# A change to a kernel

A Trainium2 kernel in Tile. Each change is traced through the code before it is run; then its result is given, and at the end why.

## The inputs

From the reference program:

~~~python
kernel_name = 'mk_gnn_resnorm_d1_gnn_r16_0762b3'
~~~

The reference program's inputs, by name, type and shape:

~~~text
x: float32 [512, 768]
src: int32 [16896]
dst: int32 [16896]
L0_gnn_W1: float32 [768, 6144]
L0_gnn_a_src1: float32 [8, 768]
L0_gnn_a_dst1: float32 [8, 768]
L0_gnn_b1: float32 [6144]
L0_gnn_W2: float32 [6144, 768]
L0_gnn_a_src2: float32 [1, 768]
L0_gnn_a_dst2: float32 [1, 768]
L0_gnn_b2: float32 [768]
~~~

## The kernel

This version passes the check below. Lines that stand in the diff are not repeated here, as marked.

~~~python
from contextlib import ExitStack
import concourse.bass as bass
import concourse.tile as tile
from concourse import mybir
from concourse._compat import with_exitstack
from concourse.masks import make_identity
F32 = mybir.dt.float32
F16 = mybir.dt.float16
BF16 = mybir.dt.bfloat16
I32 = mybir.dt.int32
AF = mybir.ActivationFunctionType
ALU = mybir.AluOpType
AX = mybir.AxisListType
NEG_SLOPE = 0.2
EPS_DEN = 1e-16
EPS_LN = 1e-5
NO_EDGE = -1e30
@with_exitstack
def kernel_body(
    ctx: ExitStack,
    tc: tile.TileContext,
    x: bass.AP,
    src: bass.AP,
    dst: bass.AP,
    w1: bass.AP,
    a_src1: bass.AP,
    a_dst1: bass.AP,
    b1: bass.AP,
    w2: bass.AP,
    a_src2: bass.AP,
    a_dst2: bass.AP,
    b2: bass.AP,
    out: bass.AP,
):
    nc = tc.nc
    P = 128
    N, D = x.shape
    H = a_src1.shape[0]
    E = src.shape[0]
    NT = N // P
    DC = D // P
    HALF = D // 2
    EC = E // P
    EH = EC // 2
    HK = DC // 2
    HN = N // 2
    L, R = slice(0, HALF), slice(HALF, D)
    assert N == NT * P and NT == 4 and D == DC * P and E == EC * P and EC == 2 * EH and EH <= P
    assert N <= 512 and HALF <= 512 and DC == 2 * HK
    const = ctx.enter_context(tc.tile_pool(name="const", bufs=1))
    keep = ctx.enter_context(tc.tile_pool(name="keep", bufs=1))
# ... lines 52 to 64 stand in the diff
        t_ = hpool.tile([P, NT, D], F32, name="hs")
        for t in range(NT):
            nc.sync.dma_start(t_[:, t, :], x[t * P:(t + 1) * P, :])
        return t_
    W1, W2, A = {}, {}, {}
    def load_w(W, h, slot, m):
        W[h] = []
        for r in range(2):
            w = wpool.tile([P, HK, D], F32, name=f"{slot}{r}")
            for k in range(r * HK, (r + 1) * HK):
                nc.sync.dma_start(w[:, k - r * HK, :], m[k * P:(k + 1) * P, :])
            W[h].append(w)
        t1 = wpool.tile([P, HK, HALF], F32, name=f"{slot}t1")
        upper = m[:HK * P, :].rearrange("(k p) d -> p k d", p=P)
        nc.sync.dma_start(t1, upper[:, :, L])
        nc.gpsimd.dma_start(t1, upper[:, :, R], accum_op=ALU.add)
        W[h].append(t1)
        def rest():
            nc.gpsimd.dma_start(W[h][0][:, :, R], m[HK * P:, R].rearrange("(k p) d -> p k d", p=P),
                                accum_op=ALU.add)
        return rest
    def load_w1(h, slot="w1"):
        return load_w(W1, h, slot, w1[:, h * D:(h + 1) * D])
    def load_w2(h, slot="w2"):
        return load_w(W2, h, slot, w2[h * D:(h + 1) * D, :])
# ... lines 90 to 96 stand in the diff
    W1[0] = [wpool.tile([P, HK, D], F32, name=f"w1{r}") for r in range(2)]
    for tiles, cols in (((2,), L), ((3,), R), ((0, 1), None)):
        for t in tiles:
            nc.scalar.dma_start(x_sb[:, t, :], x[t * P:(t + 1) * P, :])
        if cols is not None:
# ... lines 102 to 115 stand in the diff
    make_identity(nc, ident)
    eps_ln = const.tile([P, 1], F32, name="eps_ln")
    nc.vector.memset(eps_ln, EPS_LN)
    ones = const.tile([P, 1], F32, name="ones")
    nc.vector.memset(ones, 1.0)
    picks = const.tile([P, 2], F32, name="picks")
    for j in range(2):
        nc.vector.tensor_reduce(picks[:, j:j + 1], ident.rearrange("p (j k) -> p k j", k=32)[:, j, :], axis=AX.X,
# ... lines 124 to 132 stand in the diff
            nc.tensor.transpose(psi[:, (2 * j + r) * EH:(2 * j + r + 1) * EH], idx_f[:, j, r, :],
                                ident[:EH, :EH])
    nc.vector.tensor_copy(idx, psi[:, :2 * EC].rearrange("p (j c) -> p j c", j=2))
# ... lines 136 to 142 stand in the diff
            runs.append([c, c])
# ... lines 144 to 152 stand in the diff
                                   accum_out=stray)
    pst = tr.tile([P, 512], F32, name="tr")
    nc.tensor.matmul(pst[:1, :1], stray, ones, start=True, stop=True)
    flag = const.tile([1, 1], I32, name="flag")
    nc.vector.tensor_copy(flag, pst[:1, :1])
    cnt = keep.tile([P, NT, N], F32, name="cnt")
    absent = keep.tile([P, NT, N], BF16, name="absent")
    xT = keep.tile([P, DC, N], F32, name="xT")
    xS = keep.tile([P, 3, HK, HN], F32, name="xS")
    scr = keep.tile([P, D], BF16, name="scr")
    V = keep.tile([P, DC, 2], F32, name="V")
    al2 = keep.tile([P, 2, NT], F32, name="al2")
    own2 = keep.tile([P, NT], F32, name="own2")
    def left(aT, s):
        a11, a12 = aT[:, :HK, :HN], aT[:, HK:, :HN]
        a21, a22 = aT[:, :HK, HN:], aT[:, HK:, HN:]
        tt = nc.vector.tensor_tensor
        return dict(P1=a11, P2=a12, P3=s[:, 2], P4=a22, P5=s[:, 0], P6=s[:, 1], P7=a21), [
            lambda: tt(s[:, 0], a21, a22, op=ALU.subtract),
            lambda: tt(s[:, 1], s[:, 0], a11, op=ALU.subtract),
            lambda: tt(a21, a11, a21, op=ALU.subtract),
            lambda: tt(s[:, 2], a12, s[:, 1], op=ALU.add),
        ]
    def right(W_, slot):
        lo, hi, t1 = W_
        b11, t3, b21, b22 = lo[:, :, L], lo[:, :, R], hi[:, :, L], hi[:, :, R]
        t2, t4 = (wpool.tile([P, HK, HALF], F32, name=f"{slot}t{j}") for j in (2, 4))
        tt = nc.vector.tensor_tensor
        return dict(P1=b11, P2=b21, P3=b22, P4=t4, P5=t1, P6=t2, P7=t3), [
            lambda: tt(t2, t1, b22, op=ALU.add),
            lambda: tt(t4, t2, b21, op=ALU.add),
        ]
    def product(ps, A_, B_, p, i, start):
        for k in range(HK):
            nc.tensor.matmul(ps[:, :HALF], A_[p][:, k, i * P:(i + 1) * P], B_[p][:, k, :],
                             start=start and k == 0, stop=k == HK - 1, skip_group_check=True)
    HS, AL, BC = {}, {}, {}
    def new_alpha(h):
        AL[h] = (small.tile([P, NT], F32, name="al_s"), small.tile([P, NT], F32, name="al_d"))
    def logits(h, feats, t):
        for al, a, sign in zip(AL[h], A[h], (1.0, -1.0)):
            nc.vector.scalar_tensor_tensor(scr, feats[:, t, :], sign, a, op0=ALU.mult,
                                           op1=ALU.mult, accum_out=al[:, t:t + 1])
    def projection(h, XA, B_):
        HS[h] = hs = hpool.tile([P, NT, D], F32, name="hs")
        new_alpha(h)
        bank = {}
        tt = nc.vector.tensor_tensor
        def pair(p, i, start, empty):
            def multiply():
                if start:
                    bank[i] = mm.tile([P, 512], F32, name="mm")
                product(bank[i], XA, B_, p, i, start)
            return multiply, lambda: empty(i, bank[i][:, :HALF])
        steps = [
            ("P1", True, lambda i, ps: nc.scalar.copy(hs[:, 2 + i, L], ps)),
            ("P2", False, lambda i, ps: nc.scalar.copy(hs[:, i, L], ps)),
            ("P6", True, lambda i, ps: tt(hs[:, i, R], hs[:, 2 + i, L], ps, op=ALU.add)),
            ("P7", True, lambda i, ps: tt(hs[:, 2 + i, R], hs[:, i, R], ps, op=ALU.add)),
            ("P4", False, lambda i, ps: tt(hs[:, 2 + i, L], hs[:, i, R], ps, op=ALU.add)),
            ("P5", True, lambda i, ps: tt(hs[:, 2 + i, R], ps, hs[:, 2 + i, R], op=ALU.subtract)),
            ("P3", False, lambda i, ps: tt(hs[:, i, R], ps, hs[:, i, R], op=ALU.subtract)),
        ]
        return [pair(p, i, start, empty) for p, start, empty in steps for i in range(2)]
    def second(h, A_, B_):
        bank = {}
        def pair(p, i, start, acc, new):
            def multiply():
                if start:
                    bank[i] = mm.tile([P, 512], F32, name="mm")
                product(bank[i], A_, B_, p, i, start)
            def empty():
                a, ps = acc(i), bank[i][:, :HALF]
                if new and (h == 0 or h == H - 1 and p == "P1"):
                    nc.vector.tensor_scalar(a, ps, -1.0 if p == "P7" else 1.0, None, op0=ALU.mult)
                else:
                    nc.vector.tensor_tensor(a, a, ps, op=ALU.subtract if p == "P7" else ALU.add)
            return multiply, empty
        steps = [
            ("P1", True, lambda i: u2[:, i, :], True),
            ("P2", False, lambda i: h2[:, i, L], True),
            ("P6", True, lambda i: u2[:, i, :], False),
            ("P7", True, lambda i: h2[:, 2 + i, R], True),
            ("P4", False, lambda i: h2[:, 2 + i, L], True),
            ("P5", True, lambda i: h2[:, 2 + i, R], False),
# ... lines 238 to 243 stand in the diff
            for j, k in enumerate(ks):
                nc.tensor.transpose(ps[:, j * P:(j + 1) * P], x_sb[:, t, k * P:(k + 1) * P], ident)
            nc.scalar.copy(xT[:, ks.start:ks.stop, t * P:(t + 1) * P],
                           ps[:, :len(ks) * P].rearrange("p (k n) -> p k n", n=P))
    b1T = const.tile([P, H * DC], F32, name="b1T")
    nb1T = const.tile([P, H * DC], F32, name="nb1T")
    def counted(t, ps):
        nc.scalar.copy(cnt[:, t, :], ps[:, :N])
        nc.scalar.activation(absent[:, t, :], ps[:, :N], AF.Relu, bias=far, scale=NO_EDGE)
    def whole_projection(h):
        HS[h] = hs = hpool.tile([P, NT, D], F32, name="hs")
        new_alpha(h)
        bank = {}
        def step(t, cols, r):
            def multiply():
                if r == 0:
                    bank[t, cols.start] = mm.tile([P, 512], F32, name="mm")
                ps = bank[t, cols.start][:, :HALF]
                for k in range(HK):
                    nc.tensor.matmul(ps, xT[:, r * HK + k, t * P:(t + 1) * P], W1[h][r][:, k, cols],
                                     start=r == 0 and k == 0, stop=r == 1 and k == HK - 1)
                if r == 1:
                    nc.scalar.copy(hs[:, t, cols], ps)
# ... lines 267 to 273 stand in the diff
            nc.tensor.transpose(BC[h][:, t * P:(t + 1) * P],
                                AL[h][0][:, t:t + 1].to_broadcast([P, P]), ident)
    def lift(h, t):
        q = qpool.tile([P, N], F32, name="q")
# ... lines 278 to 380 stand in the diff
    def rank(q, t):
        nmax = small.tile([P, 1], F32, name="nmax")
        nc.vector.tensor_tensor_reduce(out=q, in0=q, in1=absent[:, t, :], scale=1.0, scalar=-NO_EDGE,
                                       op0=ALU.add, op1=ALU.min, accum_out=nmax)
        nc.scalar.activation(q, q, AF.Exp, bias=nmax, scale=-1.0)
        return q
    def weigh(q, t, scale=True):
        den = small.tile([P, 1], F32, name="den")
        nc.vector.scalar_tensor_tensor(q, q, 1.0, cnt[:, t, :], op0=ALU.mult, op1=ALU.mult,
                                       accum_out=den)
        rden = small.tile([P, 1], F32, name="rden")
        nc.vector.tensor_scalar(rden, den, EPS_DEN, None, op0=ALU.add)
        nc.vector.reciprocal(rden, rden)
        if scale:
            nc.vector.tensor_scalar(q, q, rden, None, op0=ALU.mult)
        return rden
    def turn(q, t):
        ps = tr.tile([P, 512], F32, name="tr")
# ... lines 399 to 416 stand in the diff
        pairs[n][0]()
        if n > 4:
            pairs[n - 1][1]()
# ... lines 420 to 459 stand in the diff
        spread(h + 1)
        pairs[2][0]()
        gsums[2]()
        pairs[3][0]()
        gsums[3]()
        pairs[2][1]()
        pairs[3][1]()
        q = []
        for n in range(2, 7):
            for m, _ in pairs[2 * n:2 * n + 2]:
                m()
            if n < 6:
                q.append(scores(h + 1, n - 2))
            if n > 2:
                weigh(q[n - 3], n - 3)
            for _, e in pairs[2 * n:2 * n + 2]:
                e()
        if h + 2 < H:
            load_w2(h + 1)()
        if h + 2 < H:
            B_, sums = right(W1[h + 2], "w1")
            pairs = projection(h + 2, XA, B_)
            B2, sums2 = right(W2[h + 1], "w2")
            for n in range(14):
# ... lines 484 to 493 stand in the diff
        else:
# ... lines 495 to 508 stand in the diff
        finish.append(aggregate(H - 1, c))
# ... lines 510 to 516 stand in the diff
            sums2.pop(0)()
    rows = tr.tile([P, 512], F32, name="tr")
    nc.vector.memset(rows, 0.0)
    def add_rows(lhsT, rhs, j, cols, start, stop):
        nc.tensor.matmul(rows[32 * j:32 * j + 2, cols], lhsT, rhs, start=start, stop=stop,
                         tile_position=(0, 32 * j), skip_group_check=True)
    every = slice(0, N)
    pairs = second(H - 1, GA, B2)
    pairs[0][0]()
    for c in range(4):
        add_rows(V[:, c, :], gT[:, c, :], c, every, True, c == 3)
    pairs[1][0]()
    pairs[0][1]()
    finish.pop(0)()
    for c in (4, 5):
# ... lines 532 to 538 stand in the diff
    pairs[1][1]()
    pairs[2][0]()
    BC[H] = bc.tile([P, 512], F32, name="bc")
    nc.tensor.matmul(BC[H][:, :N], picks[:, 0:1].to_broadcast([P, P]), row2, start=True, stop=True)
    own = tr.tile([P, 512], F32, name="tr")
    for t in range(NT):
        nc.tensor.matmul(own[:, t:t + 1], row2[:, t * P:(t + 1) * P], picks[:, 1:2], start=True, stop=True)
    gsums[2]()
    pairs[3][0]()
    gsums[3]()
    nc.vector.tensor_copy(own2, own[:, :NT])
    AL[H] = (None, own2)
    pairs[2][1]()
    pairs[3][1]()
    q, rden = [], []
    for n in range(2, 7):
        for m, _ in pairs[2 * n:2 * n + 2]:
# ... lines 556 to 571 stand in the diff
        for g, cols in enumerate((L, R)):
            ps = mm.tile([P, 512], F32, name="mm")
            for s in (2, 3, 0, 1):
                nc.tensor.matmul(ps[:, :HALF], PT[:, s, t * P:(t + 1) * P], h2[:, s, cols],
                                 start=(s == 2), stop=(s == 1))
            if t == g == 0:
                turn(q[3], 3)
# ... lines 579 to 584 stand in the diff
        nc.scalar.activation(rstd, mv[:, 1:2], AF.Sqrt, bias=eps_ln)
        nc.vector.reciprocal(rstd, rstd)
        nc.vector.tensor_scalar(y[:, t, :], y[:, t, :], mv[:, 0:1], rstd, op0=ALU.subtract, op1=ALU.mult)
        nc.sync.dma_start(out[t * P:(t + 1) * P, :], y[:, t, :])
_INS = ['x', 'src', 'dst', 'L0_gnn_W1', 'L0_gnn_a_src1', 'L0_gnn_a_dst1', 'L0_gnn_b1',
        'L0_gnn_W2', 'L0_gnn_a_src2', 'L0_gnn_a_dst2', 'L0_gnn_b2']
_OUTS = [((512, 768), 'float32')]
def kernel(**inputs):
    import numpy as _np
    import concourse.bacc as _bacc
    import concourse.tile as _tile
    from concourse import mybir as _mybir
    from concourse.bass_utils import run_bass_kernel_spmd as _run
    nc = _bacc.Bacc("TRN2", target_bir_lowering=False, num_devices=1)
    arrays, args = {}, []
    for name in _INS:
        a = _np.ascontiguousarray(inputs[name])
        arrays[f"in_{name}_dram"] = a
        args.append(nc.dram_tensor(f"in_{name}_dram", a.shape, _mybir.dt.from_np(a.dtype), kind="ExternalInput").ap())
    for i, (shape, dtype) in enumerate(_OUTS):
        dt = _mybir.dt.from_np(_np.dtype(dtype))
        args.append(nc.dram_tensor(f"out_{i}_dram", shape, dt, kind="ExternalOutput").ap())
    with _tile.TileContext(nc) as tc:
        kernel_body(tc, *args)
    r = _run(nc, [arrays], core_ids=[0])
    got = tuple(r.results[0][f"out_{i}_dram"] for i in range(len(_OUTS)))
    return got[0]
~~~

## The check

Each version is built for the chip and then run in the instruction-level simulator with its race detector on. The run must end, and the outputs must be finite and agree with the reference within bounds. A version can fail by a data race, a semaphore race, a deadlock, NaN or inf, wrong values, a read of memory that it has not written, or a refusal by the build. The simulator fills memory that was never written with NaN and refuses most reads of bytes that still belong to an earlier tile. Tile gives a tile its slot at its first write; tiles of one tag take their slots in the order in which the code first writes them, while other ready work may be reordered; a deadlock over slots is found when the kernel is built. The race detector takes semaphore waits and drains, with what follows from them, as order. Queue order serves between TensorE's matmuls and transposes, except in the row-tile case below; on another engine it does not order a compute instruction's write after an earlier compute instruction's read, whatever the distance. It also counts as data races, when nothing orders them, two engines on one PSUM bank and 32-partition quadrant, reads included; two matmuls from different row tiles of one tiling mode into one bank and quadrant; and two Pool instructions in which different Q7 cores both read or both write the same 16 partitions, the cores being counted from each operand's start partition. A wait on an engine's compute instruction covers its earlier compute instructions. Most reads of SBUF or PSUM bytes last written under another tensor's name are refused, padding included.

## Change 1, to the kernel above

~~~diff
--- before.py
+++ after.py
@@ -52,13 +52,16 @@
     wpool = ctx.enter_context(tc.tile_pool(name="weights", bufs=1))
     hpool = ctx.enter_context(tc.tile_pool(name="hpool", bufs=2))
     small = ctx.enter_context(tc.tile_pool(name="small", bufs=4))
+    qpool = ctx.enter_context(tc.tile_pool(name="qpool", bufs=4))
+    counting = ExitStack()
+    ohp = counting.enter_context(tc.tile_pool(name="onehot", bufs=1))
     mm = ctx.enter_context(tc.tile_pool(name="mm", bufs=5, space=bass.MemoryType.PSUM))
     tr = ctx.enter_context(tc.tile_pool(name="tr", bufs=2, space=bass.MemoryType.PSUM))
     bc = ctx.enter_context(tc.tile_pool(name="bc", bufs=1, space=bass.MemoryType.PSUM))
     ctx.enter_context(tc.manual_schedule())
     def row_bcast(ap_row):
         return bass.AP(tensor=ap_row.tensor, offset=ap_row.offset, ap=[[0, P], [1, D]])
-    idx_i = const.tile([EH, 2, 2, P], I32, name="idx_i")
+    idx_i = ohp.tile([EH, 2, 2, P], I32, name="idx_i")
     for j, v in enumerate((dst, src)):
         nc.sync.dma_start(idx_i[:, j], v.rearrange("(r c p) -> c r p", p=P, c=EH))
     def load_x():
@@ -90,7 +93,7 @@
     def load_a(h, a_s, a_d):
         A[h] = []
         for name, a in (("a_s", a_s), ("a_d", a_d)):
-            v = wpool.tile([P, D], F32, name=name, bufs=2)
+            v = wpool.tile([P, D], F32, name=name)
             nc.sync.dma_start(v, row_bcast(a))
             A[h].append(v)
     x_sb = hpool.tile([P, NT, D], F32, name="hs")
@@ -102,14 +105,10 @@
             for r in range(2):
                 nc.sync.dma_start(W1[0][r][:, :, cols],
                                   w1[r * HK * P:(r + 1) * HK * P, cols].rearrange("(k p) d -> p k d", p=P))
-    b1_rows = const.tile([H * DC, P], F32, name="b1_rows")
+    b1_rows = ohp.tile([H * DC, P], F32, name="b1_rows")
     nc.sync.dma_start(b1_rows, b1.rearrange("(j p) -> j p", p=P))
-    load_w1(1, "w2")()
     load_a(0, a_src1[0], a_dst1[0])
-    load_a(1, a_src1[1], a_dst1[1])
-    b2_bc = const.tile([P, D], F32, name="b2_bc")
-    nc.sync.dma_start(b2_bc, row_bcast(b2))
-    nodes = const.tile([P, N], F16, name="nodes")
+    nodes = ohp.tile([P, N], F16, name="nodes")
     nc.gpsimd.iota(nodes, pattern=[[1, N]], base=0, channel_multiplier=0,
                    allow_small_or_imprecise_dtypes=True)
     ident = const.tile([P, P], F32, name="ident")
@@ -124,9 +123,9 @@
                                 op=ALU.add)
     far = const.tile([P, 1], F32, name="far")
     nc.vector.memset(far, -NO_EDGE)
-    idx_f = const.tile([EH, 2, 2, P], F32, name="idx_f")
+    idx_f = ohp.tile([EH, 2, 2, P], F32, name="idx_f")
     nc.vector.tensor_copy(idx_f, idx_i)
-    idx = const.tile([P, 2, EC], F32, name="idx")
+    idx = ohp.tile([P, 2, EC], F32, name="idx")
     psi = tr.tile([P, 512], F32, name="tr")
     for j in range(2):
         for r in range(2):
@@ -136,7 +135,7 @@
     B = 32
     W = 2 * B
     first = [min(max(round(((c + 0.5) * P * N / E) / B - 1), 0), N // B - 2) for c in range(EC)]
-    base = const.tile([P, EC], F32, name="base")
+    base = ohp.tile([P, EC], F32, name="base")
     runs = []
     for c in range(EC):
         if not runs or first[c] != first[runs[-1][0]]:
@@ -144,9 +143,9 @@
         runs[-1][1] = c + 1
     for lo, hi in runs:
         nc.gpsimd.memset(base[:, lo:hi], float(first[lo] * B))
-    rel = const.tile([P, EC], F16, name="rel")
+    rel = ohp.tile([P, EC], F16, name="rel")
     nc.vector.tensor_tensor(rel, idx[:, 0, :], base, op=ALU.subtract)
-    below = const.tile([P, EC], F16, name="below")
+    below = ohp.tile([P, EC], F16, name="below")
     nc.vector.tensor_scalar(below, rel, 0.0, None, op0=ALU.is_lt)
     stray = const.tile([P, 1], F32, name="stray")
     nc.vector.scalar_tensor_tensor(below, rel, float(W), below, op0=ALU.is_ge, op1=ALU.add,
@@ -238,6 +237,7 @@
             ("P3", False, lambda i: h2[:, i, R], True),
         ]
         return [pair(p, i, *rest) for p, *rest in steps for i in range(2)]
+    load_w1(1, "w2")()
     def turn_x(t):
         for ks in (range(4), range(4, DC)):
             ps = mm.tile([P, 512], F32, name="mm")
@@ -267,7 +267,6 @@
             return multiply
         groups = ((2, L), (3, L), (2, R), (3, R), (0, L), (0, R), (1, L), (1, R))
         return [step(t, cols, r) for t, cols in groups for r in range(2)]
-    qpool = ctx.enter_context(tc.tile_pool(name="qpool", bufs=4))
     def spread(h):
         BC[h] = bc.tile([P, 512], F32, name="bc")
         for t in range(NT):
@@ -278,103 +277,104 @@
         nc.scalar.activation(q, BC[h][:, :N], AF.Identity, bias=AL[h][1][:, t:t + 1], scale=-1.0)
         nc.vector.scalar_tensor_tensor(q, q, NEG_SLOPE, q, op0=ALU.mult, op1=ALU.min)
         return q
-    with tc.tile_pool(name="onehot", bufs=4) as ohp:
-        order = []
-        for g in range(NT):
-            rs = [list(range(lo, hi)) for lo, hi in runs if lo * NT // EC == g]
-            while any(rs):
-                order.append([r.pop(0) for r in rs if r])
-        hits = {}
-        for c in range(EC):
-            for k in range(2):
-                hits[first[c] + k] = hits.get(first[c] + k, 0) + 1
-        todo = dict(hits)
-        cps, done = {}, 0
-        od = ohp.tile([P, EC, W], BF16, name="odw", bufs=1)
-        def destinations(lo, hi):
-            hi = min(hi, EC)
-            nc.vector.tensor_tensor(od[:, lo:hi, :],
-                                    rel[:, lo:hi].unsqueeze(2).to_broadcast([P, hi - lo, W]),
-                                    nodes[:, :W].unsqueeze(1).to_broadcast([P, hi - lo, W]),
-                                    op=ALU.is_equal)
-        def sources(wave):
-            hot = {}
+    order = []
+    for g in range(NT):
+        rs = [list(range(lo, hi)) for lo, hi in runs if lo * NT // EC == g]
+        while any(rs):
+            order.append([r.pop(0) for r in rs if r])
+    hits = {}
+    for c in range(EC):
+        for k in range(2):
+            hits[first[c] + k] = hits.get(first[c] + k, 0) + 1
+    todo = dict(hits)
+    cps, done = {}, 0
+    od = ohp.tile([P, EC, W], BF16, name="odw", bufs=1)
+    def destinations(lo, hi):
+        hi = min(hi, EC)
+        nc.vector.tensor_tensor(od[:, lo:hi, :],
+                                rel[:, lo:hi].unsqueeze(2).to_broadcast([P, hi - lo, W]),
+                                nodes[:, :W].unsqueeze(1).to_broadcast([P, hi - lo, W]),
+                                op=ALU.is_equal)
+    def sources(wave):
+        hot = {}
+        for c in wave:
+            hot[c] = ohp.tile([P, N], BF16, name="os", bufs=28)
+            nc.vector.tensor_scalar(hot[c], nodes, idx[:, 1, c:c + 1], None, op0=ALU.is_equal)
+        return hot
+    def count(wave, hot):
+        nonlocal done
+        for k in range(2):
             for c in wave:
-                hot[c] = ohp.tile([P, N], BF16, name="os", bufs=28)
-                nc.vector.tensor_scalar(hot[c], nodes, idx[:, 1, c:c + 1], None, op0=ALU.is_equal)
-            return hot
-        def count(wave, hot):
-            nonlocal done
-            for k in range(2):
-                for c in wave:
-                    b = first[c] + k
-                    t, r = b * B // P, b * B % P
-                    if t not in cps:
-                        cps[t] = tr.tile([P, 512], F32, name="tr")
-                    nc.tensor.matmul(cps[t][r:r + B, :N], od[:, c, k * B:(k + 1) * B], hot[c],
-                                     start=todo[b] == hits[b], stop=todo[b] == 1,
-                                     tile_position=(0, r), skip_group_check=True)
-                    todo[b] -= 1
-            while done < NT and all(todo[b] == 0 for b in range(done * P // B, (done + 1) * P // B)):
-                counted(done, cps[done])
-                done += 1
-        XA, xsums = left(xT, xS)
-        B1, tsums = right(W1[1], "w2")
-        items = whole_projection(0)
-        turns = {0: 2, 2: 3, 6: 0, 10: 1}
-        wholes = len(items)
-        extra = {2: xsums[:1], 3: tsums[:1], 4: [*tsums[1:], lambda: logits(0, HS[0], 2)],
-                 5: [xsums[1], lambda: logits(0, HS[0], 3)], 6: [*xsums[2:], lambda: logits(0, HS[0], 0)],
-                 7: [lambda: logits(0, HS[0], 1)]}
-        BW = 4
-        batches = [order[i:i + BW] for i in range(0, len(order), BW)]
-        pos, ready, quarter = 0, 0, EC // NT
-        for n, batch in enumerate(batches):
-            while ready <= max(c for wave in batch for c in wave):
-                destinations(ready, ready + quarter)
-                ready += quarter
-            hot = [sources(wave) for wave in batch]
-            for f in extra.pop(n, []):
-                f()
-            want = min(2 + ((n + 1) * (wholes + 4) * BW + len(order) - 1) // len(order), wholes + 4)
-            while pos < want:
-                if pos == wholes:
-                    pairs = projection(1, XA, B1)
-                    items += [lambda p=p: (p[0](), p[1]()) for p in pairs[:4]]
-                if pos in turns:
-                    turn_x(turns[pos])
-                items[pos]()
-                pos += 1
-            if n == 2:
-                psb = mm.tile([P, 512], F32, name="mm")
-                nc.tensor.transpose(psb[:, :H * DC], b1_rows, ident[:H * DC, :H * DC])
-                nc.scalar.copy(b1T, psb[:, :H * DC])
-                nc.scalar.activation(nb1T, psb[:, :H * DC], AF.Copy, scale=-1.0)
-            if n + 1 == len(batches):
-                spread(0)
-                q = [lift(0, t) for t in range(NT)]
-            if n == 1:
-                again = nc.values_load(flag[:1, :1], min_val=0, max_val=E)
-            for wave, h_ in zip(batch, hot):
-                count(wave, h_)
-        assert not extra and pos == len(items) and done == NT
-        with tc.If(again != 0):
-            for t in range(NT):
-                ps = mm.tile([P, 512], F32, name="mm")
-                for c in range(EC):
-                    o1 = ohp.tile([P, P], BF16, name="od")
-                    o2 = ohp.tile([P, N], BF16, name="os", bufs=28)
-                    nc.vector.tensor_scalar(o1, nodes[:, t * P:(t + 1) * P], idx[:, 0, c:c + 1], None,
-                                            op0=ALU.is_equal)
-                    nc.vector.tensor_scalar(o2, nodes, idx[:, 1, c:c + 1], None, op0=ALU.is_equal)
-                    nc.tensor.matmul(ps[:, :N], o1, o2, start=c == 0, stop=c == EC - 1)
-                counted(t, ps)
+                b = first[c] + k
+                t, r = b * B // P, b * B % P
+                if t not in cps:
+                    cps[t] = tr.tile([P, 512], F32, name="tr")
+                nc.tensor.matmul(cps[t][r:r + B, :N], od[:, c, k * B:(k + 1) * B], hot[c],
+                                 start=todo[b] == hits[b], stop=todo[b] == 1,
+                                 tile_position=(0, r), skip_group_check=True)
+                todo[b] -= 1
+        while done < NT and all(todo[b] == 0 for b in range(done * P // B, (done + 1) * P // B)):
+            counted(done, cps[done])
+            done += 1
+    XA, xsums = left(xT, xS)
+    B1, tsums = right(W1[1], "w2")
+    items = whole_projection(0)
+    turns = {0: 2, 2: 3, 6: 0, 10: 1}
+    wholes = len(items)
+    extra = {2: xsums[:1], 3: tsums[:1], 4: [*tsums[1:], lambda: logits(0, HS[0], 2)],
+             5: [xsums[1], lambda: logits(0, HS[0], 3)], 6: [*xsums[2:], lambda: logits(0, HS[0], 0)],
+             7: [lambda: logits(0, HS[0], 1)]}
+    BW = 4
+    batches = [order[i:i + BW] for i in range(0, len(order), BW)]
+    pos, ready, quarter = 0, 0, EC // NT
+    for n, batch in enumerate(batches):
+        while ready <= max(c for wave in batch for c in wave):
+            destinations(ready, ready + quarter)
+            ready += quarter
+        hot = [sources(wave) for wave in batch]
+        for f in extra.pop(n, []):
+            f()
+        want = min(2 + ((n + 1) * (wholes + 4) * BW + len(order) - 1) // len(order), wholes + 4)
+        while pos < want:
+            if pos == wholes:
+                pairs = projection(1, XA, B1)
+                items += [lambda p=p: (p[0](), p[1]()) for p in pairs[:4]]
+            if pos in turns:
+                turn_x(turns[pos])
+            items[pos]()
+            pos += 1
+        if n == 2:
+            psb = mm.tile([P, 512], F32, name="mm")
+            nc.tensor.transpose(psb[:, :H * DC], b1_rows, ident[:H * DC, :H * DC])
+            nc.scalar.copy(b1T, psb[:, :H * DC])
+            nc.scalar.activation(nb1T, psb[:, :H * DC], AF.Copy, scale=-1.0)
+        if n + 1 == len(batches):
+            spread(0)
+            q = [lift(0, t) for t in range(NT)]
+        if n == 1:
+            again = nc.values_load(flag[:1, :1], min_val=0, max_val=E)
+        for wave, h_ in zip(batch, hot):
+            count(wave, h_)
+    assert not extra and pos == len(items) and done == NT
+    with tc.If(again != 0):
+        for t in range(NT):
+            ps = mm.tile([P, 512], F32, name="mm")
+            for c in range(EC):
+                o1 = ohp.tile([P, P], BF16, name="od", bufs=4)
+                o2 = ohp.tile([P, N], BF16, name="os", bufs=28)
+                nc.vector.tensor_scalar(o1, nodes[:, t * P:(t + 1) * P], idx[:, 0, c:c + 1], None,
+                                        op0=ALU.is_equal)
+                nc.vector.tensor_scalar(o2, nodes, idx[:, 1, c:c + 1], None, op0=ALU.is_equal)
+                nc.tensor.matmul(ps[:, :N], o1, o2, start=c == 0, stop=c == EC - 1)
+            counted(t, ps)
+    counting.close()
     late = ctx.enter_context(tc.tile_pool(name="late", bufs=1))
     h2 = late.tile([P, NT, D], F32, name="h2")
     u2 = late.tile([P, 2, HALF], F32, name="u2")
     gT = late.tile([P, DC, N], F32, name="gT")
     gS = late.tile([P, 3, HK, HN], F32, name="gS")
     PT = late.tile([P, NT, N], F32, name="PT")
+    pS = late.tile([P, 3, 2, HN], F32, name="pS")
     work = ctx.enter_context(tc.tile_pool(name="work", bufs=2))
     def scores(h, t):
         return rank(lift(h, t), t)
@@ -399,18 +399,97 @@
         for s in range(NT):
             nc.tensor.transpose(ps[:, s * P:(s + 1) * P], q[:, s * P:(s + 1) * P], ident)
         nc.scalar.copy(PT[:, :, t * P:(t + 1) * P], ps[:, :N].rearrange("p (s d) -> p s d", d=P))
+    def elu(h, c, z, cols, name, spare=None):
+        j = h * DC + c
+        n = z.shape[-1]
+        neg = work.tile([P, n], F32, name=f"n{name}")
+        pos = work.tile([P, n], F32, name=f"z{name}") if spare is None else spare
+        nc.scalar.activation(neg, z, AF.Relu, bias=nb1T[:, j:j + 1], scale=-1.0)
+        nc.scalar.activation(pos, z, AF.Relu, bias=b1T[:, j:j + 1])
+        nc.scalar.activation(neg, neg, AF.Exp, scale=-1.0)
+        return lambda: nc.vector.scalar_tensor_tensor(gT[:, c, cols], neg, -1.0, pos, op0=ALU.add, op1=ALU.add)
     def aggregate(h, c):
         ps = mm.tile([P, 512], F32, name="mm")
         for s in range(NT):
             nc.tensor.matmul(ps[:, :N], HS[h][:, s, c * P:(c + 1) * P], PT[:, s, :],
                              start=(s == 0), stop=(s == NT - 1))
-        j = h * DC + c
-        neg = work.tile([P, N], F32, name="neg")
-        pos = work.tile([P, N], F32, name="pos")
-        nc.scalar.activation(neg, ps[:, :N], AF.Relu, bias=nb1T[:, j:j + 1], scale=-1.0)
-        nc.scalar.activation(pos, ps[:, :N], AF.Relu, bias=b1T[:, j:j + 1])
-        nc.scalar.activation(neg, neg, AF.Exp, scale=-1.0)
-        return lambda: nc.vector.scalar_tensor_tensor(gT[:, c, :], neg, -1.0, pos, op0=ALU.add, op1=ALU.add)
+        return elu(h, c, ps[:, :N], slice(0, N), "r")
+    near, far_ = slice(0, HN), slice(HN, N)
+    def left_sums(h):
+        hs = HS[h]
+        a11, a12, a21, a22 = hs[:, :2, L], hs[:, 2:, L], hs[:, :2, R], hs[:, 2:, R]
+        s1, s2, s4 = (gS.rearrange("p a k n -> p a (k n)")[:, j, :].rearrange("p (k n) -> p k n", k=2)
+                      for j in range(3))
+        tt = nc.vector.tensor_tensor
+        return dict(P1=a11, P2=a12, P3=s4, P4=a22, P5=s1, P6=s2, P7=a21), [
+            lambda: tt(s1, a21, a22, op=ALU.subtract),
+            lambda: tt(s2, s1, a11, op=ALU.subtract),
+            lambda: tt(a21, a11, a21, op=ALU.subtract),
+            lambda: tt(s4, a12, s2, op=ALU.add),
+        ]
+    def right_sums():
+        b11, b12, b21, b22 = PT[:, :2, near], PT[:, :2, far_], PT[:, 2:, near], PT[:, 2:, far_]
+        t1, t2, t4 = pS[:, 0], pS[:, 1], pS[:, 2]
+        tt = nc.vector.tensor_tensor
+        return dict(P1=b11, P2=b21, P3=b22, P4=t4, P5=t1, P6=t2, P7=b12), [
+            lambda: tt(t1, b11, b12, op=ALU.add),
+            lambda: tt(t2, t1, b22, op=ALU.add),
+            lambda: tt(b12, b12, b22, op=ALU.add),
+            lambda: tt(t4, t2, b21, op=ALU.add),
+        ]
+    def mixed(h, A_, B_, between):
+        tt = nc.vector.tensor_tensor
+        bank, u, w, zr = {}, {}, {}, {}
+        finish = []
+        def part(c, j, p, start):
+            ps = bank[c][j // 2][:, j % 2 * HN:(j % 2 + 1) * HN]
+            for k in range(2):
+                nc.tensor.matmul(ps, A_[p][:, k, c * P:(c + 1) * P], B_[p][:, k, :], start=start and k == 0,
+                                 stop=k == 1, skip_group_check=True)
+            return ps
+        def products1(c):
+            bank[c] = [mm.tile([P, 512], F32, name="mm") for _ in range(2)]
+            u[c] = work.tile([P, HN], F32, name="u")
+            nc.scalar.copy(u[c], part(c, 0, "P1", True))
+            return part(c, 1, "P6", True), part(c, 2, "P7", True), part(c, 3, "P5", True)
+        def combine1(c, p6, p7, p5):
+            w[c] = work.tile([P, HN], F32, name="w")
+            zr[c] = work.tile([P, N], F32, name="zr")
+            tt(u[c], u[c], p6, op=ALU.add)
+            tt(w[c], u[c], p7, op=ALU.add)
+            tt(zr[c][:, far_], p5, w[c], op=ALU.subtract)
+        def products2(c):
+            return part(c, 0, "P2", False), part(c, 2, "P4", False), part(c, 3, "P3", False)
+        def combine2(c, p4, p3):
+            tt(zr[c][:, near], w[c], p4, op=ALU.add)
+            tt(u[c], p3, u[c], op=ALU.subtract)
+        def rest(c):
+            return [elu(h, HK + c, zr[c], slice(0, N), "r", spare=zr[c]), elu(h, c, u[c], far_, "l", spare=u[c])]
+        combine1(0, *products1(0))
+        combine1(1, *products1(1))
+        between[0]()
+        p2, *ps = products2(0)
+        finish = [elu(h, 0, p2, near, "l")]
+        combine2(0, *ps)
+        finish += rest(0)
+        ps = products1(2)
+        for f in finish:
+            f()
+        combine1(2, *ps)
+        between[1]()
+        p2, *ps = products2(1)
+        finish = [elu(h, 1, p2, near, "l")]
+        combine2(1, *ps)
+        finish += rest(1)
+        p2, *ps = products2(2)
+        finish[0]()
+        finish[1]()
+        last_ = [elu(h, 2, p2, near, "l")]
+        combine2(2, *ps)
+        finish[2]()
+        last_ += rest(2)
+        return last_
+    load_a(1, a_src1[1], a_dst1[1])
     for t in range(NT):
         rank(q[t], t)
     for n in range(4, 14):
@@ -420,40 +499,53 @@
         if n in (5, 7, 8, 9):
             t = (5, 7, 8, 9).index(n)
             weigh(q[t], t)
+        if n == 7:
+            AA, sums = left_sums(0)
+            for f in sums[:2]:
+                f()
         if 8 <= n < 12:
             turn(q[n - 8], n - 8)
+        if n == 10:
+            for f in sums[2:]:
+                f()
         if n > 11:
             logits(1, HS[1], n - 10)
     pairs[13][1]()
+    BB, sums = right_sums()
+    for f in sums:
+        f()
     load_w2(0)()
     B2, pending = right(W2[0], "w2")
     for h in range(H - 1):
         if h + 2 < H:
             load_w1(h + 2)()
-            load_a(h + 2, a_src1[h + 2], a_dst1[h + 2])
         else:
             last_sum = load_w2(H - 1, "w1")
-            load_a(H, a_src2[0], a_dst2[0])
+            A[H] = []
+            for j, a in ((2, a_src2[0]), (4, a_dst2[0])):
+                v = wpool.tile([P, HK, HALF], F32, name=f"w1t{j}").rearrange("p k n -> p (k n)")[:, :D]
+                nc.sync.dma_start(v, row_bcast(a))
+                A[H].append(v)
         GA, gsums = left(gT, gS)
-        finish = []
-        for c in range(DC):
-            finish.append(aggregate(h, c))
-            if c:
-                finish.pop(0)()
-            if c in (0, 2 if h + 2 < H else 1):
-                logits(h + 1, HS[h + 1], c // 2 if h + 2 < H else c)
-            if h + 2 == H and c > 1:
-                for k in ((0, 1), (2,), (3,), (4, 5))[c - 2]:
+        def rows(t):
+            logits(h + 1, HS[h + 1], t)
+            for f in pending:
+                f()
+            pending.clear()
+            if h + 2 == H:
+                for k in range(t * HK, (t + 1) * HK):
                     for v, a, sign in zip(range(2), A[H], (1.0, -1.0)):
                         nc.vector.scalar_tensor_tensor(scr, W2[H - 1][k // HK][:, k % HK, :], sign, a, op0=ALU.mult,
                                                        op1=ALU.mult, accum_out=V[:, k, v:v + 1])
-            if c > 1 and pending:
-                pending.pop(0)()
+        finish = mixed(h, AA, BB, [lambda: rows(0), lambda: rows(1)])
+        if h + 2 < H:
+            load_a(h + 2, a_src1[h + 2], a_dst1[h + 2])
         pairs = second(h, GA, B2)
         for m, _ in pairs[:2]:
             m()
         pairs[0][1]()
-        finish.pop(0)()
+        for f in finish:
+            f()
         gsums[0]()
         gsums[1]()
         pairs[1][1]()
@@ -484,10 +576,18 @@
                 pairs[n][0]()
                 if n < 2:
                     sums[n]()
+                if n == 1:
+                    AA, sums3 = left_sums(h + 1)
                 pairs[n][1]()
-                if n in (1, 3, 5, 7):
-                    turn(q[n // 2], n // 2)
-                if n in (8, 10):
+                if n < 4:
+                    turn(q[n], n)
+                if 1 <= n < 5:
+                    sums3.pop(0)()
+                if n == 5:
+                    BB, sums3 = right_sums()
+                if 5 <= n < 9:
+                    sums3.pop(0)()
+                if n in (9, 10):
                     sums2.pop(0)()
                 if n in (11, 13):
                     logits(h + 2, HS[h + 2], 2 + (n - 11) // 2)
@@ -495,14 +595,16 @@
             for t in range(NT):
                 turn(q[t], t)
             last_sum()
-            B2, sums2 = right(W2[H - 1], "w1")
+            B2, sums2 = right(W2[H - 1], "w2")
     xr = load_x()
+    b2_bc = wpool.tile([P, HK, D], F32, name="w20")[:, 0, :]
+    nc.sync.dma_start(b2_bc, row_bcast(b2))
     AL[H] = (al2[:, 0, :], al2[:, 1, :])
     GA, gsums = left(gT, gS)
     finish = []
     parts = [(h2[:, 2 + i, L], i, ALU.add) for i in range(2)] + [
         (h2[:, j + i, R], i, ALU.subtract) for j in (2, 0) for i in range(2)]
-    def fold():
+    def fold(parts):
         for part, i, op in parts:
             nc.vector.tensor_tensor(part, part, u2[:, i, :], op=op)
     for c in range(DC):
@@ -510,7 +612,7 @@
         if c:
             finish.pop(0)()
         if c == 0:
-            fold()
+            fold(parts)
         elif c < 5:
             logits(H, h2, c - 1)
         if c in (2, 4):
@@ -532,7 +634,7 @@
         add_rows(V[:, c, :], gT[:, c, :], c - 4, every, False, True)
     for t in range(NT):
         add_rows(al2[:, :, t], ident, 2, slice(t * P, (t + 1) * P), False, t == NT - 1)
-    row2 = work.tile([P, N], F32, name="neg")
+    row2 = work.tile([P, N], F32, name="nr")
     nc.scalar.copy(row2, rows[:, :N])
     gsums[0]()
     gsums[1]()
@@ -556,16 +658,20 @@
             m()
         if n < 6:
             q.append(scores(H, n - 2))
+        empty = [e for _, e in pairs[2 * n:2 * n + 2]]
+        empty[0]()
         if n > 2:
             rden.append(weigh(q[n - 3], n - 3, scale=False))
-        for _, e in pairs[2 * n:2 * n + 2]:
-            e()
-        if n == 2:
-            fold()
+        empty[1]()
+        if n == 3:
+            fold(parts[:2])
+        elif n == 4:
+            fold(parts[2:])
         if n > 3:
             turn(q[n - 4], n - 4)
-    for t in range(NT):
-        nc.gpsimd.tensor_tensor(xr[:, t, :], xr[:, t, :], b2_bc, op=ALU.add)
+    def bias(t):
+        nc.vector.tensor_tensor(xr[:, t, :], xr[:, t, :], b2_bc, op=ALU.add)
+    bias(0)
     y = hpool.tile([P, NT, D], F32, name="hs")
     for t in range(NT):
         st = small.tile([P, 2, nc.vector.BN_STATS_DIM], F32, name="st")
@@ -579,6 +685,8 @@
             nc.vector.scalar_tensor_tensor(y[:, t, cols], ps[:, :HALF], rden[t], xr[:, t, cols],
                                            op0=ALU.mult, op1=ALU.add)
             nc.vector.bn_stats(st[:, g, :], y[:, t, cols])
+            if g == 0 and t + 1 < NT:
+                bias(t + 1)
         mv = small.tile([P, nc.vector.BN_AGGR_DIM], F32, name="mv")
         nc.vector.bn_aggr(mv, st)
         rstd = small.tile([P, 1], F32, name="rstd")
~~~

### Trace

1. The hunks in order.
 - Pools: `qpool` and `ohp` open earlier and `ohp` closes through `counting`. `idx_i`, `b1_rows`, `nodes`, `idx_f`, `idx`, `base`, `rel`, `below` move from `const` to `ohp`.
 - `load_a` goes from two buffers to one; the `load_w1(1, "w2")()` and `load_a(1, ...)` calls move later, and the early `b2_bc` goes.
 - The counting block is dedented, and `od` gets `bufs=4`. `late` gains `pS` [P,3,2,256].
 - `elu`, `left_sums`, `right_sums`, `mixed` are new: a seven-product form of the aggregation, with two `mm` banks per `c` and `work` tags u, w, zr, nr, nl, zl.
 - Head loop: `mixed` replaces `aggregate`; `A[H]` lives in tags w1t2 and w1t4; the `right` of the last head uses "w2".
 - Tail: `b2_bc` in tag w20, `fold(parts)` split, `row2` in tag nr, and the bias add moves to VectorE.

2. Pools. `counting.close()` comes after the `If`, the last reader of `nodes` and `idx`. `b1_rows` is read at n == 2. `flag`, `stray`, `far`, `ident` stay in `const`. Between `ohp` and its close only PSUM pools open, so `ohp` is on top of SBUF. No moved tile is read after the close.

3. `load_a` with one slot. `A[1]` waits for the readers of `A[0]`, which are `logits(0, ...)` in `extra` at batches 4 to 7, ahead of the new place. `load_a(h + 2, ...)` comes after `mixed`, which holds `rows(0)` and `rows(1)`, the last readers of `A[h + 1]`. The next use is `logits(h + 2, ...)`, later. That closes.

4. `A[H]` takes w1t2 and w1t4: 3*384 = 1152 elements, cut to 768, and DMA writes all 768. `right(W2[H - 1], "w2")` takes w2t2 and w2t4, so `A[H]` survives to `logits(H, ...)`. `b2_bc` in w20 is written by its DMA before `bias(0)`; the W2[H-2] tile there has been consumed by `second`. Closed.

5. Space in the late phase, in bytes:
 - keep: 8192+4096+12288+9216+1536+128 = 35456.
 - weights: 2*(9216+9216+3*4608) = 64512, plus a_s and a_d 6144.
 - hpool 24576; qpool 8192.
 - late: 12288+3072+12288+9216+8192+6144 = 51200.
 - work: 2*(2048+2048+4*1024) = 16384.
 - const and small: about 2240.
 The sum is about 208700, against about 208 KiB. It fits by about 4 KiB on the printed tiles. In the counting phase `late` and `work` are absent and `ohp` is about 35 KB plus 144 bytes per `EC`, which also fits.

6. Slots in `mixed`. `u` has two slots and `products1(2)` writes the third `u` by `nc.scalar.copy` before `for f in finish: f()`, whose third item reads `u[0]` as `pos`. Does this block? The copy waits on ScalarE. The `f` run on VectorE and wait only for Relu and Exp activations that ScalarE was given before the copy. No cycle. `w[2]` needs `w[0]`, last read in `combine2(0)`; `zr[2]` comes after the `f`. The tag nl has six uses, each freed by an earlier `f` or `finish[k]`. The five `mm` banks: four for c = 0, 1, then the fifth and the ones of c = 0, whose readers are all issued. No deadlock follows.

7. Algebra of `mixed`. With s1 = a21-a22, s2 = s1-a11, s3 = a11-a21, s4 = a12+s2, and t1 = b11+b12, t2 = t1+b22, t3 = b12+b22, t4 = t2+b21, the needed results are:
 - C11 = P1+P2.
 - C21 = P1+P6+P7+P4.
 - C22 = P5-(P1+P6+P7).
 - C12 = P5+P3-(P1+P6).
 In the code `u` = P1 then P1+P6, `w` = P1+P6+P7, and far `zr` = P5-`w`: right. Then near `zr` = `w` + `p4`, so `p4` must be P4 alone. `u` = `p3` - `u`, so `p3` must be P5+P3. And `elu(h, 0, p2, near, "l")` uses `p2` as C11, so it must be P1+P2. The question is what the banks hold.

8. Bits of bank 1, columns 0-255 (slot 2) and 256-511 (slot 3). `part(c, 2, "P7", True)` clears the bank and sets slot 2. `part(c, 3, "P5", True)` is a `first_mm` in the same bank and all four quadrants. The Trainium skill's PSUM page says it clears the bits of the whole 2 KiB bank, not only the output's columns, and leaves the data. So P7 stays readable, slot 2's bits are clear, and slot 3's are set. `part(c, 2, "P4", False)` at k=0 overwrites and at k=1 adds: P4 alone, as needed. `part(c, 3, "P3", False)` adds: P5+P3, as needed. Bank 1 is right.

9. Bits of bank 0, for c = 0. `part(c, 0, "P1", True)` sets columns 0-255, and `u` copies P1. Then `part(c, 1, "P6", True)` has `start and k == 0` true, a `first_mm` in that same bank: slot 0's bits go clear. `part(c, 0, "P2", False)` at k=0 finds clear bits and overwrites P1; k=1 adds. `p2` is therefore P2 alone. Is P1 added elsewhere for C11? `combine2` and `rest` touch only `zr` and `u`, and `elu` adds only the bias. So gT[:, c, near] for c = 0, 1, 2 lacks a11*b11, half of the source nodes.

10. Could another reading of `start` save it? If `start` cleared only its own columns, `p2` would be P1+P2, but then slot 2 would hold P7+P4 and near `zr` would count P7 twice. The two banks want opposite effects from a second `start`, so either reading gives a wrong block. `skip_group_check=True` keeps a group check from speaking up, and the page says such a mistake gives wrong numbers and no error.

11. Order around these banks. ScalarE's copy of P1 and TensorE's P6 share a bank, and VectorE reads `p6` while P2 comes later; Tile serialises same-bank pairs of two engines within a tensor. All matmuls here use full row tiles. No race arises. The values stay finite: every slot is written before it is read.

12. Remaining places. `left_sums(h + 1)` changes `HS[h + 1]` in place after its logits are done, and it overwrites `gS` after `second(h)` has issued its readers. `right_sums` at n == 5 follows the last `turn` at n == 3. `fold(parts[:2])` at n == 3 follows the P7 and P4 work on those parts' banks; it adds the finished `u2` (P6 at n == 2). `parts[2:]` at n == 4 are plain additions into `h2`, and their order with P5 or P3 does not matter where `h2` is already seeded (head H-1 keeps `new` seeding for P1 only). `rows` is a function before it becomes a tile, and `add_rows` is called only after. The VectorE bias add has SBUF operands. Nothing fails there.

13. Weighing. The build and the order close on the printed lines. The missing P1 in C11 is certain on every schedule and affects the near half of channels L for every head but the last. It passes through ELU into the second layer with no scaling that would hide it. The forecast is finite but wrong values.

Verdict before the run: it gives wrong values (chance of passing: 4 in 100).

### Result

The version read memory that it had not written, or went out of bounds.

~~~text
RuntimeError: Attempt to read data for sbuf tensor gT_3563 (id: 1242) accessed memory that's potentially conflicting with
  - odw_180 (line 291, id: 39)
~~~

## Trying a fix

The message refuses a read of `gT_3563` (id 1242) over bytes last written as `odw_180` (line 291, id 39), the closed one-hot tile. `mixed` returns `last_`; its first item writes `gT[:, 2, near]`. The head loop issues `pairs[:2]` before `for f in finish`. Those P1 products read `gT[:, :HK, :HN]`, which includes that block, so head 0 meets `odw` bytes and later heads would take the previous head's values. Replacing `aggregate` by `mixed` set this off: formerly only chunk 5 was left over. That item must precede `pairs[:2]`; popping it there leaves the two blocks P1 does not read deferred. Step 9's lost P1 is an independent wrong-value fault: P6 must keep slot 0's bits, so its `True` becomes `False`.

~~~diff
--- before.py
+++ after.py
@@ -452,5 +452,5 @@
             u[c] = work.tile([P, HN], F32, name="u")
             nc.scalar.copy(u[c], part(c, 0, "P1", True))
-            return part(c, 1, "P6", True), part(c, 2, "P7", True), part(c, 3, "P5", True)
+            return part(c, 1, "P6", False), part(c, 2, "P7", True), part(c, 3, "P5", True)
         def combine1(c, p6, p7, p5):
             w[c] = work.tile([P, HN], F32, name="w")
@@ -541,4 +541,5 @@
         if h + 2 < H:
             load_a(h + 2, a_src1[h + 2], a_dst1[h + 2])
+        finish.pop(0)()
         pairs = second(h, GA, B2)
         for m, _ in pairs[:2]:
~~~

All of `gT[:, :HK, :HN]` is now written before P1 of `second` reads it, and the other two deferred writes still precede `gsums` and P2. P1 of `mixed` clears its whole bank, so P6 without a start overwrites at k=0 and adds at k=1, while P2 adds to P1. No tile or slot is added. The risk is a further fault in the late phase, including left-out lines, that the early stop hid; passing is likely. Chance of passing: 82 in 100.

The patched version passed the check.

The run confirms both edits together: `gT[:, 2, near]` is written before `pairs[:2]`, and P2 lands on a kept P1. It tested neither edit alone, and the patched version was not run on a chip. The patch cures the fault and adds no order beyond what the data need, since P1 reads that block. The seven-product form stays, and the two other closures stay deferred.

## Why change 1 failed

The code decides it: most reads of a part of a tile, a matmul's operands included, are allowed only after a write of that part has been issued, and a deferred closure issues its write only when it is called. Before the change `aggregate` left only c = 5 pending at that place, and `a11` does not hold chunk 5.

The second fault falls under the PSUM page's rule on the zero region: a `first_mm` clears the written-bits of the whole bank in the quadrants it writes. A sum that is still to be continued therefore bears no later start in its bank and quadrants, and P6 needs none, because P1's start has left its columns clear.

By the code a chip would be harmed too: the first head would multiply leftover bytes, and a later head using `mixed` the previous head's chunk 2 (not run).

The trace in hindsight. No step visited `for m, _ in pairs[:2]: m()` ahead of `for f in finish: f()` in the head loop. Step 6 followed the closures for slots only, and stopped short of the return of `last_`. Step 11 is right for the banks of `mixed`, but it did not look at `gT`, and step 13's forecast of finite but wrong values did not come true: the run stopped at the refused read. Step 12's "Nothing fails there" holds for the fault at the places it lists, but the head loop's P1 was not among them. In step 13 the build did close, since the version ran; that the order closes is false.

Step 12 also says that `fold(parts[:2])` at n == 3 follows the P4 work, which is false: P4 is `pairs[8:10]`, issued at n == 4. Its "plain additions" for `parts[2:]` are `ALU.subtract`. Neither slip matters to the result, because in the last head P4, P5 and P3 only add to parts that are already seeded.

Steps 9 and 10 found a second fault that holds by the PSUM page. The first run stopped before the outputs were compared, so it did not show it.

To carry over. When a change defers writes in returned closures, list which part of which tile each pending closure writes, and compare that with the operand slices read by every instruction issued before that closure is called.
